# A change to a kernel

A Trainium2 kernel in raw Bass. Each change is traced through the code before it is run; then its result is given, and at the end why.

## The inputs

From the reference program:

~~~python
kernel_name = 'mk_decoder_preln_d1_seqx_r4_0616a1'
~~~

The reference program's inputs, by name, type and shape:

~~~text
x: float32 [32, 128, 512]
ctx_2048: float32 [32, 128, 512]
L0_attn_Wq: float32 [512, 512]
L0_attn_Wk: float32 [512, 512]
L0_attn_Wv: float32 [512, 512]
L0_attn_Wo: float32 [512, 512]
L0_attn_lq1: float32 [16]
L0_attn_lk1: float32 [16]
L0_attn_lq2: float32 [16]
L0_attn_lk2: float32 [16]
L0_xattn_Wq: float32 [128, 128]
L0_xattn_bq: float32 [128]
L0_xattn_Wk: float32 [128, 128]
L0_xattn_bk: float32 [128]
L0_xattn_Wv: float32 [128, 128]
L0_xattn_bv: float32 [128]
L0_xattn_Wo: float32 [128, 128]
L0_xattn_bo: float32 [128]
L0_ffn_gate_w: float32 [512, 32]
L0_ffn_w_gate: float32 [32, 512, 352]
L0_ffn_w_up: float32 [32, 512, 352]
L0_ffn_w_down: float32 [32, 352, 512]
L0_ffn_sw_gate: float32 [512, 704]
L0_ffn_sw_up: float32 [512, 704]
L0_ffn_sw_down: float32 [704, 512]
~~~

## The kernel

This version passes the check below. Parts that the changes do not touch are left out, as marked.

~~~python
# ... lines 1 to 3 stand in the diff
from concourse import mybir
from contextlib import ExitStack
NB = 32
BLK = 256
NBLK = 127
ROOM = 4096
NROW = 32 * ROOM
LAMBDA_INIT = 0.8 - 0.6 * math.exp(-0.3 * 12)
BIG = 3.0e38
C_ID, C_TRI, C_ONE, C_SEL, C_COS, C_SIN, C_MSK, C_AB, C_BI = 0, 128, 256, 384, 512, 1024, 1536, 1664, 1667
C_BA = C_BI + 1
# ... lines 15 to 22 stand in the diff
NX, NO, NC = 3, 4, 4
RE, X_SV, X_SG, X_TOK = 80, 0, 32, 64
NTOK = NB * 128
FAR = 1.0e6
f32, f32r, bf16, i32 = mybir.dt.float32, mybir.dt.float32r, mybir.dt.bfloat16, mybir.dt.int32
ALU, ACT, AX = mybir.AluOpType, mybir.ActivationFunctionType, mybir.AxisListType
def weave(rounds, *gens):
    count = [0] * len(gens)
    for k in range(1, rounds + 1):
        for i, (g, n) in enumerate(gens):
            while count[i] * rounds < k * (n or rounds):
                count[i] += 1
                next(g, None)
    for g, n in gens:
        if n is None:
            drain(g)
# ... lines 39 to 41 left out
def chain(*gens):
    for g in gens:
        yield from g
def rest(n):
    for _ in range(n):
        yield
def none(*_):
    return iter(())
def first_part(chain_a, prep, front, attend, tail, post_a, post_b, load_x=none, load_c=none, zero=none):
    for b in range(4):
        load_x(b)
    load_c(0)
# ... lines 54 to 72 stand in the diff
ITEMS = ([("s", n, s, s) for n in range(PRE) for s in range(2)] +
         [("m", b, i, b + 2) for b in range(NBLK) for i in range(2)] +
         [("s", n, s, NBLK + 2 + s) for n in range(PRE, NB) for s in range(2)])
# ... lines 76 to 78 left out
        self.last = {}
# ... lines 80 to 121 left out
def second_part(land, split, fetch, s1, s2, s3, s4, table, places):
# ... lines 123 to 145 left out
    for n in range(N + 1):
# ... lines 147 to 165 left out
        if n < N:
# ... lines 167 to 173 left out
            s2(n)
        for _ in range(3):
            next(spl, None)
        if n >= 1:
# ... lines 178 to 189 stand in the diff
    top = ExitStack()
    with top:
        def sb(stack, name, shape, dt=f32):
            return stack.enter_context(nc.sbuf_tensor(name, shape, dt))
        S = {n: top.enter_context(nc.semaphore("s_" + n)) for n in SIGNALS}
        XS = nc.dram_tensor("xs_sorted", (NROW, 512), f32, kind="Internal").ap()
        XE = nc.dram_tensor("xs_beside", (NROW, RE), f32, kind="Internal").ap()
        ps = top.enter_context(nc.psum_tensor("ps", [128, 8 * 512], f32))
        def bank(i, a=0, b=512):
            return ps[:, i * 512 + a:i * 512 + b]
        XN = nc.dram_tensor("x_normed", (NB, 128, 512), f32, kind="Internal").ap()
        AC = [nc.dram_tensor("sum_%d" % q, (NTOK + 128, 512), f32, kind="Internal").ap() for q in range(2)]
        CST = sb(top, "CST", [128, C_N])
# ... lines 203 to 209 left out
        ax = ExitStack()
        XB = sb(ax, "XB", [128, NXB, 512])
        WA = sb(ax, "WA", [128, 4, 4, 512])
        WX = sb(ax, "WX", [128, 4, 128])
        WV = sb(ax, "WV", [128, 256])
        WO = sb(ax, "WO", [128, 2, 128])
        BX = sb(ax, "BX", [128, 7])
        GW = sb(ax, "GW", [128, 4, 32])
# ... lines 218 to 228 stand in the diff
        neglam = sb(ax, "neglam", [128, 1])
        zrows = [XS[ROOM * x_:ROOM * x_ + BLK, :].rearrange("(p i) d -> p (i d)", i=2) for x_ in range(32)]
# ... lines 231 to 236 left out
        qA = sb(ax, "qA", [128, 4, 128])
        qB = sb(ax, "qB", [128, 4, 128])
        kT = sb(ax, "kT", [128, 4, 128])
        vA = sb(ax, "vA", [128, 512])
        nm = sb(ax, "nm", [128, 8])
        nb4 = sb(ax, "nb4", [128, 8])
        PA = sb(ax, "PA", [128, 8, 128])
        SU = sb(ax, "SU", [128, 32])
# ... lines 245 to 250 left out
        SQ = sb(ax, "SQ", [128, 16, 32])
        MS = sb(ax, "MS", [128, 16])
        MR = sb(ax, "MR", [128, 16])
        oT = sb(ax, "oT", [128, 4, 128])
# ... lines 255 to 257 left out
        T1 = sb(ax, "T1", [128, 2, 512])
        HI = sb(ax, "HI", [128, 2, 2, 512], f32r)
        LO = sb(ax, "LO", [128, 2, 2, 512], f32r)
        vh = sb(ax, "vh", [128, 2, 4, 8, 32])
        NM = sb(ax, "NM", [128, 4, 4])
        NT = sb(ax, "NT", [4, 512], f32r)
        ox = sb(ax, "ox", [128, 512])
        rc = sb(ax, "rc", [128, 16, 32])
# ... lines 266 to 268 left out
        x3 = sb(ax, "x3", [128, 2, 512])
# ... lines 270 to 309 left out
        YO = sb(mo, "YO", [128, NO, 512])
# ... lines 311 to 328 stand in the diff
                    m = pe.transpose(bank(b, 128 * c, 128 * c + 128), src(c), ident)
                return m
            def chain_a(b):
# ... lines 332 to 340 left out
                def proj(bk, w):
                    for ct in range(4):
                        for c in range(4):
                            m = pe.matmul(bank(bk, 128 * ct, 128 * ct + 128),
                                          WA[:, w, c, 128 * ct:128 * ct + 128], xT[:, c, :],
# ... lines 346 to 378 stand in the diff
                def turned(u):
                    pe.wait_ge(S["v_aw"], 4 * b + u + 1)
                    if u:
                        pe.wait_ge(S["v_o"], 4 * b + u)
# ... lines 383 to 414 left out
                pe.wait_ge(S["v_on"], b + 1)
                on = SQ[:, :, :].rearrange("p h d -> p (h d)")
                turn(lambda c: on[:, 128 * c:128 * c + 128], 0).then_inc(S["p_oT"], 1)
# ... lines 418 to 426 stand in the diff
                yield
                yield
                d = b % 2
                for kq in range(2):
                    src = cx[:, d, :] if kq == 0 else xm[:, :]
                    if kq == 0:
# ... lines 433 to 517 stand in the diff
                yield
                yield
# ... lines 520 to 526 stand in the diff
                m.then_inc(S["p_su"], 1)
# ... lines 528 to 541 stand in the diff
                yield
            def post_b(b):
                yield
# ... lines 545 to 555 stand in the diff
                yield
                yield
                yield
# ... lines 559 to 565 stand in the diff
                yield
# ... lines 567 to 579 stand in the diff
                return pe.matmul(out_, lh(1), rh(0), start=False, stop=last)
# ... lines 581 to 594 left out
            def s2(n):
# ... lines 596 to 649 left out
        def _(act):
            def chain_a(b):
# ... lines 652 to 657 left out
                act.activation(xT[:, :, :], bank(0), ACT.Copy).then_inc(S["a_xT"], 1)
                yield
                yield
                yield
# ... lines 662 to 671 stand in the diff
                    act.wait_ge(S["p_pv"], 4 * b)
                act.activation(vA[:, :], bank(0), ACT.Copy).then_inc(S["a_vA"], 1)
                def exps(u, part):
                    if part == 0:
                        act.wait_ge(S["v_nb"], 4 * b + u + 1)
# ... lines 677 to 683 stand in the diff
                def turned(u):
                    act.wait_ge(S["p_aw"], 4 * b + u + 1)
                    if 4 * b + u:
                        act.wait_ge(S["p_pv"], 4 * b + u)
# ... lines 688 to 720 left out
            def prep(b):
# ... lines 722 to 724 left out
                for kq in range(2):
                    yield
                    yield
# ... lines 728 to 779 stand in the diff
                yield
# ... lines 781 to 856 left out
        def _(dve):
# ... lines 858 to 866 left out
            def chain_a(b):
# ... lines 868 to 876 left out
                dve.wait_ge(S["a_qA"], b + 1)
# ... lines 878 to 889 stand in the diff
                    dve.tensor_scalar(nb4[:, :], nm[:, :], 0.25, None, ALU.mult).then_inc(S["v_nb"], 1)
                def weigh(u):
                    n = 4 * b + u
                    s1, s2 = SU[:, 8 * u:8 * u + 8:2], SU[:, 8 * u + 1:8 * u + 8:2]
# ... lines 894 to 936 left out
                dve.tensor_reduce(MS[:, :], SQ[:, :, :], AX.X, ALU.add).then_inc(S["v_ms"], 1)
# ... lines 938 to 941 left out
                dve.tensor_tensor(SQ[:, :, :], OA[:, :, :], MR[:, :].unsqueeze(2).broadcast_to([128, 16, 32]),
                                  ALU.mult).then_inc(S["v_on"], 1)
                yield
# ... lines 945 to 951 stand in the diff
                dve.wait_ge(S["v_x1"], b + 1)
                if b:
                    dve.wait_ge(S["p_r"], 4 * b)
                yield from normed(x, xm[:, :], 1, sX, b, "v_nx", "l_nx", "v_xm")
                for kq in range(2):
                    for pm in range(2):
                        w, tab, n = 2 * kq + pm, (C_COS, C_SIN)[pm], 4 * b + 2 * kq + pm + 1
# ... lines 959 to 965 stand in the diff
                    dve.wait_ge(S["v_t"], 4 * b + 2 * kq + 2)
                    dve.tensor_tensor(T1[:, 0, :], T1[:, 0, :], T1[:, 1, :], ALU.add).then_inc(S["v_tt"], 1)
                    yield
                    if kq == 0:
                        yield
# ... lines 971 to 1003 stand in the diff
                yield
                yield
                yield
                dve.wait_ge(S["p_su"], g + 1)
# ... lines 1008 to 1018 left out
                dve.tensor_tensor(on2[:, hh, :], bank(at["rc", g]), ox[:, :], ALU.mult).then_inc(S["v_on2"], 1)
# ... lines 1020 to 1025 left out
                dve.scalar_tensor_tensor(out=x, in0=bank(at["wx", b]), scalar=bo[:, 0:1], in1=x, op0=ALU.add,
                                         op1=ALU.add).then_inc(S["v_x2"], 1)
# ... lines 1028 to 1040 left out
                dve.tensor_copy(LM[:, 0:32], bank(bk, 0, 32)).then_inc(S["v_rt"], 1)
                dve.tensor_scalar(SG[:, :], bank(bk, 0, 32), -1.0, None, ALU.mult).then_inc(S["v_rt"], 1)
                groups = LM[:, 0:32].rearrange("p (g k) -> p g k", k=8)
                dve.wait_ge(S["v_rt"], r0 + 1)
                dve.tensor_reduce(G[:, 0:4], groups, AX.X, ALU.max).then_inc(S["v_rt"], 1)
# ... lines 1046 to 1050 left out
                dve.tensor_scalar(KP[:, :], G2[:, 0:4], -BIG, -1e30, ALU.not_equal, ALU.mult).then_inc(S["v_rt"], 1)
# ... lines 1052 to 1067 left out
                dve.tensor_scalar(SG[:, :], SG[:, :], 1.0, None, ALU.add).then_inc(S["v_rt"], 1)
# ... lines 1069 to 1076 left out
                dve.tensor_scalar(e3[:, d, X_SG:X_SG + 32], SG[:, :], SM[:, 0:1], None, ALU.mult).then_inc(S["v_rt"], 1)
                yield
                dve.wait_ge(S["p_rk"], b + 1)
                dve.tensor_tensor(SV[:, :], bank(at["rk", b], 0, 32), CST[:, C_BA:C_BA + 32],
                                  ALU.add).then_inc(S["v_rt"], 1)
                dve.wait_ge(S["v_rt"], r0 + 13)
                dve.tensor_tensor(e3[:, d, X_SV:X_SV + 32], SV[:, :], M[:, :], ALU.mult).then_inc(S["v_rt"], 1)
# ... lines 1084 to 1090 left out
                    yield
            dve.wait_ge(S["d_cst"], 16)
# ... lines 1093 to 1103 stand in the diff
            dve.wait_ge(S["a_le"], 1)
            dve.tensor_tensor(neglam[:, :], le[:, 1:2], le[:, 0:1], ALU.subtract).then_inc(S["v_lam"], 1)
            dve.wait_ge(S["v_lam"], 3)
            dve.tensor_scalar(neglam[:, :], neglam[:, :], -LAMBDA_INIT, None, ALU.add).then_inc(S["v_lam"], 1)
            dve.memset(G[:, :], BIG)
            dve.memset(LM[:, :], BIG)
            dve.memset(RM[:, :, :], 0.0).then_inc(S["v_pad"], 1)
            dve.wait_ge(S["p_bo"], 1)
            dve.tensor_tensor(bo[:, :], bank(7, 0, 1), BX[:, 6:7], ALU.add).then_inc(S["v_bo"], 1)
# ... lines 1113 to 1119 stand in the diff
                dve.wait_ge(S["d_xs%d" % q], 16 * NB // 2)
                dve.wait_ge(S["d_xn%d" % q], 16 * NB // 2)
# ... lines 1122 to 1267 left out
        def _(pool):
# ... lines 1269 to 1275 left out
            def chain_a(b):
                power(b, 0, sA, "v_na", "l_na")
                for k in range(28):
                    yield
                pool.wait_ge(S["v_ms"], b + 1)
                pool.tensor_scalar(MS[:, :], MS[:, :], 1.0 / 32, 1e-5, ALU.mult, ALU.add).then_inc(S["l_ms"], 1)
                pool.wait_ge(S["l_ms"], 3 * b + 1)
                pool.tensor_tensor(MR[:, :], MS[:, :], mh[:, :], ALU.pow).then_inc(S["l_ms"], 1)
                pool.wait_ge(S["l_ms"], 3 * b + 2)
                pool.tensor_scalar(MR[:, :], MR[:, :], 1.0 - LAMBDA_INIT, None, ALU.mult).then_inc(S["l_ms"], 1)
                yield from rest(7)
            def prep(b):
# ... lines 1288 to 1291 left out
                for kq in range(2):
# ... lines 1293 to 1295 left out
                    pool.wait_ge(S["a_hi"], 2 * b + kq + 1)
                    pool.tensor_tensor(LO[:, d, kq, :], T1[:, 0, :], HI[:, d, kq, :].bitcast(f32),
                                       ALU.subtract).then_inc(S["l_lo"], 1)
                    if kq == 0:
# ... lines 1300 to 1308 stand in the diff
                yield from rest(3)
            def post_b(b):
                d = b % 2
                power(b, 2, ST3[:, b, :], "v_n3", "l_n3")
# ... lines 1313 to 1347 left out
            def added(n):
# ... lines 1349 to 1354 left out
                if r == 1:
                    for e in range(PRE):
                        name, count = C.stored(e)
# ... lines 1358 to 1370 left out
            def s4(n):
                kind, a, i, k = ITEMS[n]
                if kind == "m":
                    added(n)
                    if C.row[n] == C.rows - 1:
                        for o in range(len(C.outs) - 2, len(C.outs)):
                            name, count = C.stored(o)
# ... lines 1378 to 1386 left out
        def _(sp):
            def load_x(b):
                if b >= NXB:
                    sp.wait_ge(S["v_x3"], b - NXB + 1)
                    sp.wait_ge(S["d_xs%d" % (b % 2)], 16 * ((b - NXB) // 2 + 1))
# ... lines 1392 to 1398 stand in the diff
                sp.wait_ge(S["l_z"], 1)
                for z in zrows:
                    sp.dma_start(z, zt[:, :]).then_inc(S["d_z"], 16)
# ... lines 1402 to 1404 left out
                for i in range(NB // 2):
                    sp.dma_start(AC[1][256 * i:256 * i + 256, :].rearrange("(p i) d -> p (i d)", i=2), zt[:, 0:1024]
                                 ).then_inc(S["d_z"], 16)
                for q in range(2):
                    sp.dma_start(AC[q][NTOK:NTOK + 128, :], zt[:, 0:512]).then_inc(S["d_z"], 16)
# ... lines 1410 to 1425 stand in the diff
                yield
                yield
                sp.wait_ge(S["v_x2"], b + 1)
# ... lines 1429 to 1438 left out
            for n, w in enumerate(("Wq", "Wk", "Wv", "Wo")):
                sp.dma_start(WA[:, n, :, :], I[w].rearrange("(c p) n -> p c n", p=128)).then_inc(S["d_w"], 16)
            sp.dma_start(WX[:, :, :], I["wx"]).then_inc(S["d_w"], 16)
            sp.dma_start(WV[:, :], I["wv"]).then_inc(S["d_w"], 16)
            sp.dma_start(WO[:, :, :], I["wo"]).then_inc(S["d_w"], 16)
# ... lines 1444 to 1453 stand in the diff
            def land(k):
                q, w = k % 2, SETS[k]
                if k >= 2:
                    sp.wait_ge(S["a_sp"], 6 * (k - 1))
                    sp.wait_ge(S["v_sp"], 6 * (k - 1))
                done = S["d_wt%d" % q]
# ... lines 1460 to 1512 left out
def constants():
    c = np.zeros((128, C_N), np.float32)
    p = np.arange(128)
    c[:, C_ID:C_ID + 128] = np.eye(128)
    c[:, C_TRI:C_TRI + 128] = p[:, None] < p[None, :]
    c[:, C_ONE:C_ONE + 128] = 1.0
    c[:, C_SEL:C_SEL + 128] = p[:, None] == (p[None, :] // 32) * 32 + 16
    inv = (np.float32(1.0) / np.float32(10000.0) ** (np.arange(0, 16, 2, dtype=np.float32) / np.float32(16))
           ).astype(np.float32)
    pos = (np.arange(512, dtype=np.float32)[:, None] * inv[None, :]).astype(np.float32)
    cos, sin = np.cos(pos).astype(np.float32), np.sin(pos).astype(np.float32)
    for r in range(128):
        d = r % 16
        c[r, C_COS:C_COS + 512] = cos[:, d % 8]
        c[r, C_SIN:C_SIN + 512] = -sin[:, d % 8] if d < 8 else sin[:, d % 8]
    c[:, C_MSK:C_MSK + 128] = np.where(p[None, :] > p[:, None], -1e30, 0.0)
    c[:, C_AB] = p % 32 < 16
    c[:, C_AB + 1] = p % 32 >= 16
    c[16, C_AB + 2] = 1.0
    c[:, C_BI] = p
# ... lines 1533 to 1545 stand in the diff
    Wk, Wq = g["L0_xattn_Wk"], g["L0_xattn_Wq"]
    wx = np.zeros((128, 4, 128), np.float32)
    bx = np.zeros((128, 7), np.float32)
    wv = np.zeros((128, 256), np.float32)
    wo = np.zeros((128, 2, 128), np.float32)
    turned = (np.arange(8)[:, None] * 16 + swap[None, :]).ravel()
    for kq, (W, b) in enumerate(((Wk, g["L0_xattn_bk"]), (Wq, g["L0_xattn_bq"]))):
        for pm, r in enumerate((np.arange(128), turned)):
            wx[:, 2 * kq + pm, :] = W[r, :].T
            bx[:, 2 * kq + pm] = b[r]
    for hh in range(2):
        for j in range(4):
            rows = 16 * (4 * hh + j) + np.arange(16)
            wv[:, 128 * hh + 32 * j:128 * hh + 32 * j + 16] = g["L0_xattn_Wv"][rows, :].T
            wo[32 * j:32 * j + 16, hh, :] = g["L0_xattn_Wo"][:, rows].T
# ... lines 1561 to 1567 stand in the diff
        "w_down": g["L0_ffn_w_down"], "sw_gate": g["L0_ffn_sw_gate"], "sw_up": g["L0_ffn_sw_up"],
        "sw_down": g["L0_ffn_sw_down"],
    }
    return {k: np.ascontiguousarray(v) for k, v in a.items()}
# ... lines 1572 to 1583 left out
~~~

## The check

Each version is built for the chip and then run in the instruction-level simulator with its race detector on. The run must end, and the outputs must be finite and agree with the reference within bounds. A version can fail by a data race, a semaphore race, a deadlock, NaN or inf, wrong values, a read of memory that it has not written, or a refusal by the build. The simulator fills memory that was never written with NaN and refuses most reads of bytes that still belong to an earlier tile.

## Change 1, to the kernel above

~~~diff
--- before.py
+++ after.py
@@ -1,3 +1,4 @@
+import itertools
 import math
 import numpy as np
 import concourse.bass as bass
@@ -15,8 +16,6 @@
 C_END = C_BA + 32
 C_N = C_END + 1
 NZ = 64 + NB // 2 + 2
-SPREAD = (0, 0, 1, 1, 0, 0, 1, 0, 1, 0)
-W_KHI, W_KLO, W_QHI, W_QLO = 6, 5, 2, 0
 NXB = 6
 AS = 17
 PRE = 4
@@ -54,19 +53,19 @@
     load_c(1)
     drain(chain_a(0))
     drain(prep(0))
-    weave(36, (chain_a(1), None), (front(0, 0), 18))
+    weave(36, (chain_a(1), None), (front(0, 0), 9))
     zero()
     for b in range(NB):
         ga = chain_a(b + 2) if b + 2 < NB else none()
         more = b + 1 < NB
         weave(20, (chain(tail(b - 1, 1), post_a(b - 1), prep(b + 1) if more else none()) if b else prep(1), None),
-              (chain(rest(4), attend(b, 0)), None), (front(b, 1), 20), (ga, AS))
+              (chain(rest(2), attend(b, 0)), 10), (front(b, 1), 10), (ga, AS))
         if b + 4 < NB:
             load_x(b + 4)
         if b + 2 < NB:
             load_c(b + 2)
         weave(20, (chain(tail(b, 0), post_b(b - 1) if b else none()), None),
-              (chain(rest(3), attend(b, 1)), None), (front(b + 1, 0) if more else none(), 20), (ga, AS))
+              (chain(rest(2), attend(b, 1)), 10), (front(b + 1, 0) if more else none(), 10), (ga, AS))
         drain(ga)
     drain(chain(tail(NB - 1, 1), post_a(NB - 1), post_b(NB - 1)))
 SETS = ["s0", "s1"] + list(range(NBLK)) + ["s0", "s1"]
@@ -178,12 +177,12 @@
             s4(n - 1)
         if n == mid - 1:
             drain(go_split(2))
-SIGNALS = """d_cst d_w d_rt0 d_rt1 d_z d_x0 d_x1 d_x2 d_x3 d_x4 d_x5 d_c0 d_c1 d_nt d_xs0 d_xs1 d_sc0 d_sc1
+SIGNALS = """d_cst d_w d_z d_x0 d_x1 d_x2 d_x3 d_x4 d_x5 d_c0 d_c1 d_nt d_k0 d_k1 d_k2 d_k3 d_q0 d_q1 d_q2 d_q3 d_xs0 d_xs1 d_sc0 d_sc1
 d_xn0 d_xn1 d_xi0 d_xi1 d_xi2 d_ei0 d_ei1 d_ei2 d_wt0 d_wt1 d_e0 d_e1 d_e2 d_e3 d_o0 d_o1 d_o2 d_o3 d_cb0 d_cb1 d_cb2 d_cb3 d_out0 d_out1 d_out2 d_out3
-p_bo p_xT p_q p_k p_v p_s p_aw p_pv p_oT p_wo p_r p_vx p_sp p_tp p_nt p_at p_av p_su p_rc p_wx p_x3 p_g p_rk
+p_bo p_xT p_q p_k p_v p_s p_aw p_pv p_oT p_wo p_r p_vx p_tp p_nt p_at p_av p_su p_rc p_wx p_x3 p_g p_rk
 p_cnt p_acr p_pl p_x p_gu p_h p_y
-a_le a_xT a_qA a_kT a_vA a_e a_awT a_sq a_oT a_hi a_vh a_qs a_px a_ox a_x3 a_sg a_xt a_si a_ht a_sp
-v_idb v_rep v_lam v_bo v_pad v_na v_nx v_n3 v_xn v_xm v_x3 v_qB v_nm v_nb v_cc v_aw v_o v_ms v_on v_x1 v_t v_tt v_ks
+a_le a_xT a_qA a_kT a_vA a_e a_awT a_sq a_oT a_hi a_vh a_px a_ox a_x3 a_sg a_xt a_si a_ht a_sp
+v_idb v_one v_lam v_bo v_pad v_na v_nx v_n3 v_xn v_xm v_x3 v_qB v_nm v_nb v_cc v_aw v_o v_ms v_on v_x1 v_t v_tt
 v_top v_nt v_r16 v_on2 v_x2 v_rt v_m v_si v_tab v_pl v_wr v_xt v_h v_ht v_y v_sp v_sum v_end
 l_mh l_z l_vh l_pad l_na l_nx l_n3 l_ms l_lo l_tk""".split()
 def build(nc, I, out):
@@ -218,11 +217,9 @@
         LQ = sb(ax, "LQ", [128, 4, 16])
         idb = sb(ax, "idb", [128, 128], bf16)
         mkb = sb(ax, "mkb", [128, 4, 128], bf16)
-        REP = sb(ax, "REP", [128, 8, 320], f32r)
-        KS = sb(ax, "KS", [128, 8, 512], f32r)
-        QS = sb(ax, "QS", [128, 8, 512], f32r)
-        PX = sb(ax, "PX", [128, 8, 512])
-        RT = PX[:, 0:2, :]
+        KS = sb(ax, "KS", [128, 2, 4, 512], f32r)
+        QS = sb(ax, "QS", [128, 2, 4, 512], f32r)
+        PX = sb(ax, "PX", [128, 4, 2, 512])
         lm = sb(ax, "lm", [128, 2, 16])
         ls = sb(ax, "ls", [128, 2])
         le = sb(ax, "le", [128, 2])
@@ -311,18 +308,24 @@
         CB = sb(mo, "CB", [128, NC, 2, 512])
         mo.close()
         C = Counts()
-        scores_ps = ps[:, 512:1536].rearrange("p (h k) -> p h k", k=128)
         at = {}
+        def two(key):
+            return ps[:, 512 * at[key]:512 * at[key] + 1024]
+        def scores_of(n):
+            return two(("s", n)).rearrange("p (h k) -> p h k", k=128)
         block = top.enter_context(nc.Block())
         @block.tensor
         def _(pe):
-            ring = {"n": 0, 3: None, 4: None}
-            def take(key, signal, count):
-                ring["n"] += 1
-                bk = at[key] = 3 + ring["n"] % 2
-                if ring[bk]:
-                    pe.wait_ge(*ring[bk])
-                ring[bk] = (S[signal], count)
+            ring = {1: [], 3: [], 5: []}
+            until = {1: 0, 3: 1, 5: 2}
+            taken = itertools.count(3)
+            def take(key, *last, hold=2):
+                bk = min(until, key=until.get)
+                for signal, count in ring[bk]:
+                    pe.wait_ge(S[signal], count)
+                ring[bk] = last
+                until[bk] = next(taken) + hold
+                at[key] = bk
                 return bk
             def turn(src, b):
                 for c in range(4):
@@ -346,33 +349,29 @@
                                           start=(c == 0), stop=(c == 3))
                     return m
                 pe.wait_ge(S["a_xT"], b + 1)
-                if b:
-                    pe.wait_ge(S["v_x1"], b)
-                proj(1, 0).then_inc(S["p_q"], 1)
-                yield
-                if b:
-                    pe.wait_ge(S["a_e"], 4 * b)
-                proj(2, 1).then_inc(S["p_k"], 1)
+                bk = take(("qk", b), ("v_qB", b + 1), ("a_kT", b + 1), hold=10)
+                proj(bk, 0).then_inc(S["p_q"], 1)
+                yield
+                proj(bk + 1, 1).then_inc(S["p_k"], 1)
                 yield
                 for c in range(4):
                     m = pe.matmul(bank(0), xT[:, c, :], WA[:, 2, c, :], start=(c == 0), stop=(c == 3))
                 m.then_inc(S["p_v"], 1)
                 yield
                 def scores(u):
-                    if u:
-                        pe.wait_ge(S["a_e"], 4 * b + u)
-                    else:
+                    if u == 0:
                         pe.wait_ge(S["v_qB"], b + 1)
                         pe.wait_ge(S["a_kT"], b + 1)
+                    bk = take(("s", 4 * b + u), ("a_e", 4 * b + u + 1), hold=12)
                     for r in range(2):
-                        pe.matmul(bank(1 + r), idb[:, :], mkb[:, :, :], start=True, stop=False,
+                        pe.matmul(bank(bk + r), idb[:, :], mkb[:, :, :], start=True, stop=False,
                                   skip_group_check=True)
                     for i in range(2):
                         for hf in range(2):
                             for r in range(2):
                                 q, j, ct = (qB if hf else qA), 2 * (u % 2) + r, 2 * (u // 2) + i
                                 col = i * 256 + hf * 128
-                                m = pe.matmul(bank(1 + r, col, col + 128), q[32 * j:32 * j + 32, ct, :],
+                                m = pe.matmul(bank(bk + r, col, col + 128), q[32 * j:32 * j + 32, ct, :],
                                               kT[32 * j:32 * j + 32, ct, :], start=False,
                                               stop=i == 1 and hf == 1, skip_group_check=True)
                     m.then_inc(S["p_s"], 1)
@@ -418,9 +417,9 @@
                 yield
                 yield
                 pe.wait_ge(S["a_oT"], b + 1)
-                pe.wait_ge(S["a_e"], 4 * b + 4)
+                bk = take(("wo", b), ("v_x1", b + 1), hold=6)
                 for c in range(4):
-                    m = pe.matmul(bank(1), oT[:, c, :], WA[:, 3, c, :], start=(c == 0), stop=(c == 3))
+                    m = pe.matmul(bank(bk), oT[:, c, :], WA[:, 3, c, :], start=(c == 0), stop=(c == 3))
                 m.then_inc(S["p_wo"], 1)
                 yield
             def prep(b):
@@ -433,85 +432,75 @@
                         pe.wait_ge(S["d_c%d" % d], 16 * (b // 2 + 1))
                     else:
                         pe.wait_ge(S["v_xm"], b + 1)
+                    bk = take(("r", 2 * b + kq), ("v_t", 4 * b + 2 * kq + 2), hold=4)
                     for pm in range(2):
-                        n = 4 * b + 2 * kq + pm + 1
-                        bk = take(("r", n), "v_t", n)
-                        pe.matmul(bank(bk), WX[:, 2 * kq + pm, :], src, start=True, stop=True).then_inc(S["p_r"], 1)
+                        pe.matmul(bank(bk + pm), WX[:, 2 * kq + pm, :], src, start=True, stop=True
+                                  ).then_inc(S["p_r"], 1)
                         yield
                     yield
                     if kq == 0:
-                        for s2 in range(2):
-                            n = 2 * b + s2 + 1
-                            bk = take(("vx", n), "a_vh", n)
-                            for i in range(2):
-                                sc = 2 * s2 + i
-                                m = pe.matmul(bank(bk, 256 * i, 256 * i + 256), src[:, 128 * sc:128 * sc + 128],
-                                              WV[:, :], start=True, stop=True)
-                            m.then_inc(S["p_vx"], 1)
-                            yield
+                        bk = take(("vx", b), ("a_vh", b + 1), hold=6)
+                        for sc in range(4):
+                            m = pe.matmul(bank(bk + sc // 2, 256 * (sc % 2), 256 * (sc % 2) + 256),
+                                          src[:, 128 * sc:128 * sc + 128], WV[:, :], start=True, stop=True)
+                            if sc == 3:
+                                m.then_inc(S["p_vx"], 1)
+                            if sc % 2:
+                                yield
             def front(b, hh):
                 d, g = b % 2, 2 * b + hh
-                def spread(j, kq):
-                    h = 4 * hh + j
-                    wh, wl = ((W_KHI, W_KLO), (W_QHI, W_QLO))[kq]
-                    pe.wait_ge(S["l_lo"], 2 * b + kq + 1)
-                    bk = take(("sp", g, j, kq), "a_qs" if kq else "v_ks", 4 * g + j + 1)
-                    pe.matmul(bank(bk), REP[:, h, 32 * wh:32 * wh + 128], HI[:, d, kq, :], start=True, stop=False)
-                    pe.matmul(bank(bk), REP[:, h, 32 * wl:32 * wl + 128], LO[:, d, kq, :],
-                              start=False, stop=True).then_inc(S["p_sp"], 1)
-                def top_of(j, qc):
-                    h, n = 4 * hh + j, 16 * g + 4 * j + qc + 1
-                    if qc == 0:
-                        pe.wait_ge(S["v_ks"], 4 * g + j + 1)
-                        pe.wait_ge(S["a_qs"], 4 * g + j + 1)
-                    bk = take(("tp", n), "v_top", n)
-                    pe.matmul(bank(bk), QS[:, h, 128 * qc:128 * qc + 128], KS[:, h, :],
-                              start=True, stop=True).then_inc(S["p_tp"], 1)
-                if g == 0:
-                    pe.wait_ge(S["v_rep"], 8)
-                spread(0, 0)
-                spread(0, 1)
-                yield
-                for j in range(4):
+                for p in range(2):
+                    pp = 2 * hh + p
                     for qc in range(4):
-                        top_of(j, qc)
-                        if j < 3 and qc >= 2:
-                            spread(j + 1, qc - 2)
-                        yield
-                pe.wait_ge(S["v_top"], 16 * g + 16)
-                bk = take(("nt", g), "v_nt", g + 1)
+                        n = 8 * g + 4 * p + qc
+                        if qc == 0:
+                            pe.wait_ge(S["d_k%d" % pp], 96 * (b + 1))
+                            pe.wait_ge(S["d_q%d" % pp], 96 * (b + 1))
+                        bk = take(("tp", n), ("v_top", n + 1))
+                        for i in range(2):
+                            m = pe.matmul(bank(bk + i), QS[64 * i:64 * i + 48, d, pp, 128 * qc:128 * qc + 128],
+                                          KS[64 * i:64 * i + 48, d, pp, :], start=True, stop=True)
+                        m.then_inc(S["p_tp"], 1)
+                        yield
+                pe.wait_ge(S["v_top"], 8 * g + 8)
+                bk = take(("nt", g), ("v_nt", g + 1))
                 for qc in range(4):
                     m = pe.transpose(ps[0:4, bk * 512 + 128 * qc:bk * 512 + 128 * qc + 128], NM[:, qc, :], ident)
                 m.then_inc(S["p_nt"], 1)
                 yield
             later = []
             def apply():
-                b, hh, sc, n = later.pop(0)
-                pe.wait_ge(S["a_px"], n + 4)
+                b, hh, sc = later.pop(0)
+                g = 2 * b + hh
+                pe.wait_ge(S["a_px"], 8 * g + 2 * sc + 2)
                 if sc == 0:
-                    pe.wait_ge(S["a_vh"], 2 * b + 2)
-                    if 2 * b + hh:
-                        pe.wait_ge(S["a_ox"], 2 * b + hh)
+                    pe.wait_ge(S["a_vh"], b + 1)
+                    if g:
+                        pe.wait_ge(S["a_ox"], g)
                     else:
                         pe.wait_ge(S["v_bo"], 1)
                 for j in range(4):
-                    pe.matmul(ps[32 * j:32 * j + 32, 7 * 512:8 * 512], vh[:, b % 2, sc, 4 * hh + j, :],
-                              PX[:, (n + j) % 8, :], start=(sc == 0), stop=(sc == 3),
-                              tile_position=(0, 32 * j)).then_inc(S["p_av"], 1)
+                    m = pe.matmul(ps[32 * j:32 * j + 32, 7 * 512:8 * 512], vh[:, b % 2, sc, 4 * hh + j, :],
+                                  PX[:, (8 * g + 2 * sc + j // 2) % 4, j % 2, :], start=(sc == 0), stop=(sc == 3),
+                                  tile_position=(0, 32 * j))
+                m.then_inc(S["p_av"], 1)
             def attend(b, hh):
+                d, g = b % 2, 2 * b + hh
                 for sc in range(4):
-                    for j in range(4):
-                        h, n = 4 * hh + j, 16 * (2 * b + hh) + 4 * sc + j
-                        if sc == 0 and j == 0:
-                            pe.wait_ge(S["d_nt"], 16 * (2 * b + hh + 1))
-                        if n >= 2:
-                            pe.wait_ge(S["a_px"], n - 1)
-                        pe.matmul(bank(5 + j % 2), KS[:, h, 128 * sc:128 * sc + 128], QS[:, h, :],
-                                  start=True, stop=True).then_inc(S["p_at"], 1)
-                        if sc and j == 1:
+                    for p in range(2):
+                        n, pp = 8 * g + 2 * sc + p, 2 * hh + p
+                        if sc == 0 and p == 0:
+                            pe.wait_ge(S["d_nt"], 32 * (g + 1))
+                        bk = take(("at", n), ("a_px", n + 1))
+                        for i in range(2):
+                            m = pe.matmul(bank(bk + i), KS[64 * i:64 * i + 49, d, pp, 128 * sc:128 * sc + 128],
+                                          QS[64 * i:64 * i + 49, d, pp, :], start=True, stop=True)
+                        m.then_inc(S["p_at"], 1)
+                        if sc and p == 1:
                             apply()
-                        yield
-                    later.append((b, hh, sc, n - 3))
+                        if p == 1:
+                            later.append((b, hh, sc))
+                        yield
             def tail(b, hh):
                 g = 2 * b + hh
                 apply()
@@ -520,7 +509,7 @@
                 yield
                 yield
                 pe.wait_ge(S["a_ox"], g + 1)
-                bk = take(("su", g), "v_r16", 2 * g + 1)
+                bk = take(("su", g), ("v_r16", 2 * g + 1))
                 for c in range(4):
                     m = pe.matmul(bank(bk, 4 * c, 4 * c + 4), ox[:, 128 * c:128 * c + 128],
                                   CST[:, C_SEL:C_SEL + 128:32], start=True, stop=True)
@@ -528,14 +517,14 @@
                 yield
                 yield
                 pe.wait_ge(S["v_r16"], 2 * g + 2)
-                bk = take(("rc", g), "v_on2", g + 1)
+                bk = take(("rc", g), ("v_on2", g + 1))
                 turn(lambda c: rc[:, 4 * c:4 * c + 4, :], bk).then_inc(S["p_rc"], 1)
                 yield
             def post_a(b):
                 yield
                 yield
                 pe.wait_ge(S["v_on2"], 2 * b + 2)
-                bk = take(("wx", b), "v_x2", b + 1)
+                bk = take(("wx", b), ("v_x2", b + 1))
                 for hh in range(2):
                     m = pe.matmul(bank(bk), WO[:, hh, :], on2[:, hh, :], start=(hh == 0), stop=(hh == 1))
                 m.then_inc(S["p_wx"], 1)
@@ -545,11 +534,11 @@
                 yield
                 yield
                 pe.wait_ge(S["v_x3"], b + 1)
-                bk = take(("x3", b), "a_x3", b + 1)
+                bk = take(("x3", b), ("a_x3", b + 1))
                 turn(lambda c: x3[:, b % 2, c:512:4], bk).then_inc(S["p_x3"], 1)
                 yield
                 pe.wait_ge(S["a_x3"], b + 1)
-                bk = take(("g", b), "v_rt", 15 * b + 2)
+                bk = take(("g", b), ("v_rt", 15 * b + 2))
                 for c in range(4):
                     m = pe.matmul(bank(bk, 0, 32), x3T[:, c, :], GW[:, c, :], start=(c == 0), stop=(c == 3))
                 m.then_inc(S["p_g"], 1)
@@ -559,7 +548,7 @@
                 pe.wait_ge(S["v_m"], b + 1)
                 if b == 0:
                     pe.wait_ge(S["v_pad"], 1)
-                bk = take(("rk", b), "v_rt", 15 * b + 13)
+                bk = take(("rk", b), ("v_rt", 15 * b + 13))
                 pe.matmul(bank(bk, 0, 32), CST[:, C_TRI:C_TRI + 128], M[:, :], start=True, stop=False)
                 pe.matmul(bank(bk, 0, 32), CST[:, C_ONE:C_ONE + 128], RM[:, b % 2, :],
                           start=False, stop=True).then_inc(S["p_rk"], 1)
@@ -567,13 +556,13 @@
                 for k in range(6):
                     yield
             pe.wait_ge(S["d_cst"], 16)
-            pe.wait_ge(S["d_w"], 160)
+            pe.wait_ge(S["d_w"], 192)
             for hh in range(2):
                 m = pe.matmul(bank(7, 0, 1), WO[:, hh, :], BX[:, 4 + hh:5 + hh], start=(hh == 0), stop=(hh == 1))
             m.then_inc(S["p_bo"], 1)
             first_part(chain_a, prep, front, attend, tail, post_a, post_b)
             pe.wait_ge(S["v_end"], 1)
-            pe.wait_ge(S["a_px"], 32 * NB)
+            pe.wait_ge(S["a_px"], 16 * NB)
             def three(out_, lh, rh, first, last):
                 pe.matmul(out_, lh(0), rh(0), start=first, stop=False)
                 pe.matmul(out_, lh(0), rh(1), start=False, stop=False)
@@ -662,10 +651,10 @@
                 act.wait_ge(S["p_q"], b + 1)
                 if b:
                     act.wait_ge(S["p_s"], 4 * b)
-                act.activation(qA[:, :, :], bank(1), ACT.Copy, scale=CST[:, C_AB:C_AB + 1]).then_inc(S["a_qA"], 1)
+                act.activation(qA[:, :, :], bank(at["qk", b]), ACT.Copy, scale=CST[:, C_AB:C_AB + 1]).then_inc(S["a_qA"], 1)
                 yield
                 act.wait_ge(S["p_k"], b + 1)
-                act.activation(kT[:, :, :], bank(2), ACT.Copy).then_inc(S["a_kT"], 1)
+                act.activation(kT[:, :, :], bank(at["qk", b] + 1), ACT.Copy).then_inc(S["a_kT"], 1)
                 yield
                 act.wait_ge(S["p_v"], b + 1)
                 if b:
@@ -677,7 +666,7 @@
                         if 4 * b + u:
                             act.wait_ge(S["v_aw"], 4 * b + u)
                     for h in range(4 * part, 4 * part + 4):
-                        e = act.activation(PA[:, h, :], scores_ps[:, h, :], ACT.Exp, bias=nb4[:, h:h + 1], scale=0.25,
+                        e = act.activation(PA[:, h, :], scores_of(4 * b + u)[:, h, :], ACT.Exp, bias=nb4[:, h:h + 1], scale=0.25,
                                            accum_out=SU[:, 8 * u + h:8 * u + h + 1])
                     if part:
                         e.then_inc(S["a_e"], 1)
@@ -728,52 +717,34 @@
                     yield
                     act.wait_ge(S["v_tt"], 2 * b + kq + 1)
                     if b >= 2:
-                        act.wait_ge(S["p_sp"], 16 * (b - 1))
+                        act.wait_ge(S["p_tp"], 16 * (b - 1))
                     act.activation(HI[:, d, kq, :], T1[:, 0, :], ACT.Copy).then_inc(S["a_hi"], 1)
                     if kq == 0:
-                        for s2 in range(2):
-                            n = 2 * b + s2 + 1
-                            act.wait_ge(S["p_vx"], n)
-                            if n == 1:
-                                act.wait_ge(S["l_vh"], 2)
-                            if b >= 2 and s2 == 0:
-                                act.wait_ge(S["p_av"], 32 * (b - 1))
-                            act.activation(
-                                vh[:, d, 2 * s2:2 * s2 + 2, :, 0:16].rearrange("p s h d -> p (s h) d"),
-                                bank(at["vx", n]).rearrange("p (s h) -> p s h", h=32)[:, :, 0:16],
-                                ACT.Copy).then_inc(S["a_vh"], 1)
-                            yield
+                        yield
+                        act.wait_ge(S["p_vx"], b + 1)
+                        if b == 0:
+                            act.wait_ge(S["l_vh"], 2)
+                        if b >= 2:
+                            act.wait_ge(S["p_av"], 8 * (b - 1))
+                        act.activation(vh[:, d, :, :, 0:16].rearrange("p s h d -> p (s h) d"),
+                                       two(("vx", b)).rearrange("p (s h) -> p s h", h=32)[:, :, 0:16],
+                                       ACT.Copy).then_inc(S["a_vh"], 1)
+                        yield
             def front(b, hh):
-                g = 2 * b + hh
-                def spread(j):
-                    act.wait_ge(S["p_sp"], 2 * (4 * g + j) + 2)
-                    if b and j == 0:
-                        act.wait_ge(S["p_at"], 16 * (g - 1))
-                    act.activation(QS[:, 4 * hh + j, :], bank(at["sp", g, j, 1]), ACT.Copy).then_inc(S["a_qs"], 1)
-                spread(0)
-                yield
-                for j in range(4):
-                    for qc in range(4):
-                        if j < 3 and qc == 3:
-                            spread(j + 1)
-                        yield
-                yield
+                yield from rest(9)
             def attend(b, hh):
-                for sc in range(4):
-                    for j in range(4):
-                        n = 16 * (2 * b + hh) + 4 * sc + j
-                        act.wait_ge(S["p_at"], n + 1)
-                        if n >= 8:
-                            act.wait_ge(S["p_av"], n - 7)
-                        elif n == 0:
-                            act.wait_ge(S["v_rep"], 8)
-                        act.activation(PX[:, n % 8, :], bank(5 + j % 2), ACT.Exp, scale=0.25).then_inc(S["a_px"], 1)
-                        yield
+                for k in range(8):
+                    n = 8 * (2 * b + hh) + k
+                    act.wait_ge(S["p_at"], n + 1)
+                    if n >= 4:
+                        act.wait_ge(S["p_av"], (n - 4) // 2 + 1)
+                    act.activation(PX[:, n % 4, :, :], two(("at", n)), ACT.Exp, scale=0.25).then_inc(S["a_px"], 1)
+                    yield
             def tail(b, hh):
                 g = 2 * b + hh
                 yield
                 yield
-                act.wait_ge(S["p_av"], 16 * g + 16)
+                act.wait_ge(S["p_av"], 4 * g + 4)
                 if g:
                     act.wait_ge(S["v_on2"], g)
                 act.activation(ox[:, :], bank(7), ACT.Copy).then_inc(S["a_ox"], 1)
@@ -878,12 +849,12 @@
                 yield
                 if b:
                     dve.wait_ge(S["p_s"], 4 * b)
-                dve.tensor_scalar(qB[:, :, :], bank(1), CST[:, C_AB + 1:C_AB + 2], None, ALU.mult).then_inc(S["v_qB"], 1)
+                dve.tensor_scalar(qB[:, :, :], bank(at["qk", b]), CST[:, C_AB + 1:C_AB + 2], None, ALU.mult).then_inc(S["v_qB"], 1)
                 yield
                 def tops(u):
                     n = 4 * b + u
                     dve.wait_ge(S["p_s"], n + 1)
-                    dve.tensor_reduce(nm[:, :], scores_ps, AX.X, ALU.max, negate=True).then_inc(S["v_nm"], 1)
+                    dve.tensor_reduce(nm[:, :], scores_of(n), AX.X, ALU.max, negate=True).then_inc(S["v_nm"], 1)
                     dve.wait_ge(S["v_nm"], n + 1)
                     if n:
                         dve.wait_ge(S["a_e"], n)
@@ -945,7 +916,7 @@
                 yield
                 yield
                 dve.wait_ge(S["p_wo"], b + 1)
-                dve.tensor_tensor(x, bank(1), x, ALU.add).then_inc(S["v_x1"], 1)
+                dve.tensor_tensor(x, bank(at["wo", b]), x, ALU.add).then_inc(S["v_x1"], 1)
                 yield
             def prep(b):
                 x = XB[:, b % NXB, :]
@@ -959,7 +930,7 @@
                         dve.wait_ge(S["p_r"], n)
                         if pm == 0 and 2 * b + kq:
                             dve.wait_ge(S["l_lo"], 2 * b + kq)
-                        dve.scalar_tensor_tensor(out=T1[:, pm, :], in0=bank(at["r", n]), scalar=BX[:, w:w + 1],
+                        dve.scalar_tensor_tensor(out=T1[:, pm, :], in0=bank(at["r", 2 * b + kq] + pm), scalar=BX[:, w:w + 1],
                                                  in1=CST[:, tab:tab + 512], op0=ALU.add,
                                                  op1=ALU.mult).then_inc(S["v_t"], 1)
                         yield
@@ -971,33 +942,22 @@
                         yield
             def front(b, hh):
                 g = 2 * b + hh
-                def spread(j):
-                    dve.wait_ge(S["p_sp"], 2 * (4 * g + j) + 1)
-                    if b and j == 0:
-                        dve.wait_ge(S["p_at"], 16 * (g - 1))
-                    dve.tensor_scalar(KS[:, 4 * hh + j, :], bank(at["sp", g, j, 0]), CST[:, C_AB + 2:C_AB + 3], None,
-                                      ALU.add).then_inc(S["v_ks"], 1)
-                spread(0)
-                yield
-                for j in range(4):
+                for p in range(2):
                     for qc in range(4):
-                        n = 16 * g + 4 * j + qc + 1
-                        dve.wait_ge(S["p_tp"], n)
-                        if g and j == 0 and qc == 0:
+                        n = 8 * g + 4 * p + qc
+                        dve.wait_ge(S["p_tp"], n + 1)
+                        if g and p == 0 and qc == 0:
                             dve.wait_ge(S["p_nt"], g)
-                        dve.tensor_reduce(NM[:, qc, j:j + 1], bank(at["tp", n]), AX.X, ALU.max,
-                                          negate=True).then_inc(S["v_top"], 1)
-                        if j < 3 and qc == 2:
-                            spread(j + 1)
-                        yield
-                bk = at["nt", g]
+                        dve.tensor_reduce(NM[:, qc, p:4:2], two(("tp", n)).rearrange("p (i k) -> p i k", k=512), AX.X,
+                                          ALU.max, negate=True).then_inc(S["v_top"], 1)
+                        yield
                 dve.wait_ge(S["p_nt"], g + 1)
                 if g:
-                    dve.wait_ge(S["d_nt"], 16 * g)
-                dve.tensor_copy(NT[:, :], ps[0:4, bk * 512:(bk + 1) * 512]).then_inc(S["v_nt"], 1)
+                    dve.wait_ge(S["d_nt"], 32 * g)
+                dve.tensor_copy(NT[:, :], ps[0:4, at["nt", g] * 512:at["nt", g] * 512 + 512]).then_inc(S["v_nt"], 1)
                 yield
             def attend(b, hh):
-                yield from rest(16)
+                yield from rest(8)
             def tail(b, hh):
                 g = 2 * b + hh
                 yield
@@ -1093,11 +1053,9 @@
             dve.tensor_copy(idb[:, :], ident).then_inc(S["v_idb"], 1)
             dve.tensor_copy(mkb[:, :, :], CST[:, C_MSK:C_MSK + 128].unsqueeze(1).broadcast_to([128, 4, 128])
                             ).then_inc(S["v_idb"], 1)
-            for h in range(8):
-                q = h % 2
-                dve.wait_ge(S["d_rt%d" % q], 16 * (h // 2 + 1))
-                dve.tensor_copy(REP[:, h, :], RT[:, q, 0:320]).then_inc(S["v_rep"], 1)
-            dve.wait_ge(S["d_w"], 160)
+            dve.tensor_copy(NT[:, :].rearrange("p (r k) -> p r k", k=128),
+                            CST[0:4, C_ONE:C_ONE + 128].unsqueeze(1).broadcast_to([4, 4, 128])).then_inc(S["v_one"], 1)
+            dve.wait_ge(S["d_w"], 192)
             dve.tensor_tensor(lm[:, :, :], LQ[:, 0:4:2, :], LQ[:, 1:4:2, :], ALU.mult).then_inc(S["v_lam"], 1)
             dve.wait_ge(S["v_lam"], 1)
             dve.tensor_reduce(ls[:, :], lm[:, :, :], AX.X, ALU.add).then_inc(S["v_lam"], 1)
@@ -1113,7 +1071,7 @@
             first_part(chain_a, prep, front, attend, tail, post_a, post_b)
             dve.wait_ge(S["v_rt"], 15 * NB)
             dve.wait_ge(S["p_rk"], NB)
-            dve.wait_ge(S["a_px"], 32 * NB)
+            dve.wait_ge(S["a_px"], 16 * NB)
             dve.wait_ge(S["l_n3"], 3 * NB)
             for q in range(2):
                 dve.wait_ge(S["d_sc%d" % q], 192 * NB // 2)
@@ -1300,9 +1258,9 @@
                         yield
                         yield
             def front(b, hh):
-                yield from rest(18)
+                yield from rest(9)
             def attend(b, hh):
-                yield from rest(16)
+                yield from rest(8)
             def tail(b, hh):
                 yield from rest(7)
             def post_a(b):
@@ -1392,7 +1350,7 @@
                 sp.dma_start(XB[:, b % NXB, :], I["x"][b, :, :]).then_inc(S["d_x%d" % (b % NXB)], 16)
             def load_c(b):
                 if b >= 2:
-                    sp.wait_ge(S["p_vx"], 2 * (b - 1))
+                    sp.wait_ge(S["p_vx"], b - 1)
                     sp.wait_ge(S["p_r"], 4 * (b - 2) + 2)
                 sp.dma_start(cx[:, b % 2, :], I["ctx"][b, :, :]).then_inc(S["d_c%d" % (b % 2)], 16)
             def zero():
@@ -1410,16 +1368,32 @@
             def chain_a(b):
                 yield from rest(35)
             def prep(b):
-                yield from rest(10)
+                d = b % 2
+                def stack(kq):
+                    sp.wait_ge(S["l_lo"], 2 * b + kq + 1)
+                    if b >= 2:
+                        sp.wait_ge(S["p_at"], 16 * (b - 1))
+                    for h in range(8):
+                        done = S["d_%s%d" % ("kq"[kq], h // 2)]
+                        for r in range(3):
+                            part = LO if r == 1 + kq else HI
+                            sp.dma_start((QS if kq else KS)[64 * (h % 2) + 16 * r:64 * (h % 2) + 16 * r + 16, d, h // 2, :]
+                                         .bitcast(f32), part[16 * h:16 * h + 16, d, kq, :].bitcast(f32)
+                                         ).then_inc(done, 16)
+                yield from rest(7)
+                stack(0)
+                yield from rest(3)
+                stack(1)
             def front(b, hh):
                 g = 2 * b + hh
-                yield from rest(17)
+                yield from rest(8)
                 sp.wait_ge(S["v_nt"], g + 1)
-                sp.dma_start(QS[16:17, 4 * hh:4 * hh + 4, :].bitcast(f32), NT[:, :].bitcast(f32)
-                             ).then_inc(S["d_nt"], 16)
+                for i in range(2):
+                    sp.dma_start(QS[64 * i + 48:64 * i + 49, b % 2, 2 * hh:2 * hh + 2, :].bitcast(f32),
+                                 NT[2 * i:2 * i + 2, :].bitcast(f32)).then_inc(S["d_nt"], 16)
                 yield
             def attend(b, hh):
-                yield from rest(16)
+                yield from rest(8)
             def tail(b, hh):
                 yield from rest(7)
             def post_a(b):
@@ -1444,10 +1418,10 @@
             sp.dma_start(BX[:, :], I["bx"]).then_inc(S["d_w"], 16)
             sp.dma_start(GW[:, :, :], I["gate_w"].rearrange("(p c) n -> p c n", c=4)).then_inc(S["d_w"], 16)
             sp.dma_start(LQ[:, :, :], I["lq"].partition_broadcast(128)).then_inc(S["d_w"], 16)
-            for h in range(8):
-                if h >= 2:
-                    sp.wait_ge(S["v_rep"], h - 1)
-                sp.dma_start(RT[:, h % 2, 0:320], I["rep"][:, h, :]).then_inc(S["d_rt%d" % (h % 2)], 16)
+            sp.wait_ge(S["v_one"], 1)
+            for i in range(2):
+                sp.dma_start(KS[64 * i + 48:64 * i + 49, :, :, :].rearrange("p d q t -> p (d q) t").bitcast(f32),
+                             NT[i:i + 1, :].unsqueeze(1).broadcast_to([1, 8, 512]).bitcast(f32)).then_inc(S["d_w"], 16)
             first_part(chain_a, prep, front, attend, tail, post_a, post_b, load_x, load_c, zero)
             sp.wait_ge(S["v_end"], 1)
             sp.wait_ge(S["p_rk"], NB)
@@ -1533,13 +1507,6 @@
     c[:, C_BA:C_BA + 32] = np.arange(32)[None, :] * ROOM + 1
     c[:, C_END] = NTOK + p
     return c
-def spreading():
-    r = np.zeros((128, 8, 320), np.float32)
-    for h in range(8):
-        for n, on in enumerate(SPREAD):
-            for d in range(16 if on else 0):
-                r[16 * h + d, h, 32 * n + d] = 1.0
-    return r
 def laid_out(inputs):
     g = {k: np.asarray(v) for k, v in inputs.items()}
     swap = np.concatenate([np.arange(8, 16), np.arange(0, 8)])
@@ -1561,7 +1528,7 @@
             bx[32 * j:32 * j + 16, 4 + hh] = g["L0_xattn_bv"][rows]
     bx[:, 6] = g["L0_xattn_bo"]
     a = {
-        "x": g["x"], "ctx": g["ctx_2048"], "cst": constants(), "rep": spreading(), "wx": wx, "wv": wv, "wo": wo, "bx": bx,
+        "x": g["x"], "ctx": g["ctx_2048"], "cst": constants(), "wx": wx, "wv": wv, "wo": wo, "bx": bx,
         "Wq": g["L0_attn_Wq"], "Wk": g["L0_attn_Wk"], "Wv": g["L0_attn_Wv"], "Wo": g["L0_attn_Wo"],
         "lq": np.stack([g["L0_attn_lq1"], g["L0_attn_lk1"], g["L0_attn_lq2"], g["L0_attn_lk2"]]),
         "gate_w": g["L0_ffn_gate_w"], "w_gate": g["L0_ffn_w_gate"], "w_up": g["L0_ffn_w_up"],
~~~

### Trace

1. Diff by hunk.
- Imports, constants: `itertools` added; `SPREAD`, `W_*` removed.
- `first_part`: `front` 18/20 steps become 9/10, `attend` 16 become 8.
- `SIGNALS`: `d_rt*`, `p_sp`, `a_qs`, `v_ks`, `v_rep` go; `d_k0..3`, `d_q0..3`, `v_one` come.
- Buffers: `REP`, `RT` go; `KS`, `QS` become [128,2,4,512], `PX` [128,4,2,512].
- PE: `take` hands out pairs 1-2, 3-4, 5-6; `qk`, `s`, `wo`, `at` join; `front`/`attend` work on head pairs.
- ACT, DVE: reads follow `at`; `p_av`, `a_px`, `p_vx`, `a_vh`, `v_top` counts shrink.
- SP: `stack` builds KS/QS by DMA; the NT store is two DMAs; ones rows preset; `d_w` 192.
- Host: `rep` dropped.

2. Space. KS, QS and PX each stay at 4096 fp32 = 16 KiB per partition, and REP (10 KiB) goes. No growth.

3. Data layout. `part = LO if r == 1 + kq else HI` gives K rows hi, lo, hi and Q rows hi, hi, lo over 48 rows, so the product is hi·hi + lo·hi + hi·lo. Head h sits in pair h//2, half h%2. `NM[:, qc, p:4:2]` puts (p, i) in column p+2i; the transpose gives NT row p+2i; `NT[2 * i:2 * i + 2, :]` goes to row 64i+48, pairs 2hh and 2hh+1. K row 48 holds ones from `NT[i:i + 1, :]`. All 49 rows have a writer. `attend` reads row 48 of Q after `d_nt` 32(g+1), two DMAs of 16 each. Values agree.

4. Operands. Row starts 0 and 64 are legal, and the two row halves write different banks, `bank(bk + i)`. The Trainium skill's PSUM page forbids different row tiles in one bank at once; here they never share one, since the next use of the pair waits for `v_top` or `a_px`.

5. Do the setup counts agree? Ten `d_w` DMAs plus two make 12·16 = 192. DVE writes NT, raises `v_one`, SP waits and sends, and DVE waits 192 before `first_part` overwrites NT. Closed by `dve.wait_ge(S["d_w"], 192)`.

6. Pair release. `qk` frees on `v_qB` and `a_kT`; qA's read precedes, since DVE has `dve.wait_ge(S["a_qA"], b + 1)`. `s` frees on `a_e`; the max read precedes through `v_nb`. `r` frees on the second `v_t` of its pair, `vx` on `a_vh` b+1, `at` on `a_px` n+1. Each reader lies under its release. Whether some order of takes blocks PE for ever depends partly on left-out lines of `chain_a`; the printed part shows no cycle.

7. Counts in `attend`. `p_av` rises once per `apply`, 4 per g. ACT at n=4 waits (0)//2+1 = 1, the apply that read slots 0 and 1. At n = 8g' it waits 4g'-1; at n = 8g'+2 it waits 4g', the last apply of the earlier g, which `tail` issues in its first step while `attend` rests 2. vh waits 8(b-1), ox waits 4g+4. The closing 16·NB equals 8·2·32. All agree.

8. KS/QS reuse. `stack` for b>=2 waits `p_at` 16(b-1), the end of attend(b-2,1); the `tp` reads came earlier on PE. HI is rewritten after `p_tp` 16(b-1), and those matmuls wait on all of `d_k0..3` and `d_q0..3` for b-2, so the DMA reads of HI and LO are over. LO follows through `a_hi`. The data is safe.

9. The new semaphores: `S["d_%s%d" % ("kq"[kq], h // 2)]` has a pair index but no parity in b, though the data has d = b%2. Each b adds 6·16 = 96, and PE waits `pe.wait_ge(S["d_k%d" % pp], 96 * (b + 1))`. Can stack(b+1) increment `d_k3` before PE's wait for b is known to be met? The DMA page of the Trainium skill says completion is not FIFO per issuing engine and that two DMAs in flight on one semaphore let a later one fill an earlier one's count.

10. First trip, b=0. stack(0) runs in `drain(prep(0))`, h=6,7 feeding `d_k3` to 96. front(0,0) waits only `d_k0`, `d_k1` and the matching `d_q`. In iteration 0 the first generator is `prep(1)` directly, with no tail in front. `front(0,1)` with 10 of 20 rounds steps at rounds 1, 3, 5, 7, 9: pp=2 is waited at round 1, pp=3 at its fifth step, round 9. PE's prep(1) issues its context matmuls at steps 3 and 4, rounds 3 and 4, before the `d_k3` wait.

11. From there, `p_r` leads to DVE `v_t`, `v_tt`, ACT `a_hi`, pool `l_lo` = 3, then SP's `sp.wait_ge(S["l_lo"], 2 * b + kq + 1)` = 3. `if b >= 2` skips the `p_at` wait at b=1, and ACT's `p_tp` wait is skipped too. Does DVE add an order? Its reduce of pp=3 sits at its own round 9. The inner yields of `normed` are left out, but SP reaches `stack(0)` at step 8 and PE expects `v_xm` at step 8, so `v_tt` appears to come earlier on DVE; only pp=2 reduces precede it. Nothing printed then orders stack(1)'s `d_k3` increments after PE's wait for 96.

12. Is it the same later? For b=1, tail and post_a precede prep(2): `tail` has about 7 steps, so PE's first prep matmul lands past round 9, after the `d_k3` wait. A middle trip closes the same way; at b=31 no prep follows. `d_k0` to `d_k2` close by PE order even at b=0. PE order leaves open `d_k3` between batches 0 and 1, and `d_q3` too: its first matmul of kq=1 is at round 8.

13. Weighing. Layout, counts and reuse close. The pair ring is a smaller hang risk that left-out lines keep open. The strongest doubt is step 11: whether increments of batch 1 can also meet the wait for `d_k3` >= 96. It depends on a detector that does not take one queue's completions as ordered and on the unseen yields of `normed`. The forecast is a semaphore race at the start of the run.

Verdict before the run: it fails with a semaphore race (chance of passing: 38 in 100).

### Result

The version passed the check. It also gave the right result on a Trainium2 chip.

## Why change 1 passed

A near version deadlocked:

~~~text
DeadlockException: Deadlock detected!
simulate(): machine quiescent with 17 timeline(s) still parked — deadlock:
  core 0 I-1112: parked on SemWait { wait: SyncWait { sync_type: semaphore, id: 111, ant_name: Some("s_d_nt"), wait_mode: sem_ge_imm, wait_value: Some(160), wait_reg: None }, receive_overhead_ns: 12 }
  core 0 I-27536: parked on SemWait { wait: SyncWait { sync_type: semaphore, id: 164, ant_name: Some("s_p_at"), wait_mode: sem_ge_imm, wait_value: Some(33), wait_reg: None }, receive_overhead_ns: 4 }
[cut]
~~~

From that version to this one:

~~~diff
--- before.py
+++ after.py
@@ -1351,5 +1351,5 @@
             def load_c(b):
                 if b >= 2:
-                    sp.wait_ge(S["p_vx"], 2 * (b - 1))
+                    sp.wait_ge(S["p_vx"], b - 1)
                     sp.wait_ge(S["p_r"], 4 * (b - 2) + 2)
                 sp.dma_start(cx[:, b % 2, :], I["ctx"][b, :, :]).then_inc(S["d_c%d" % (b % 2)], 16)
~~~

The change makes `m.then_inc(S["p_vx"], 1)` fire once per batch instead of twice, so every wait on `p_vx` had to be rescaled. The easiest to miss is in `load_c`. Slot `cx[:, b % 2, :]` was last read by prep(b-2), whose increment brings `p_vx` to b-1, and `sp.wait_ge(S["p_vx"], b - 1)` asks exactly that.

The near version kept `2 * (b - 1)`. load_c(2) asks 2, which prep(0) and prep(1) supply. load_c(3) asks 4, but it is called in iteration b=1, when only prep(0) to prep(2) have been issued: 3. The fourth increment belongs to prep(3), which needs the context row that load_c(3) would load. SP stops there, before front(2,0)'s NT store.

The message fits: `d_nt` at 160 is 32·(4+1), PE's wait in attend for g=4, and `p_at` at 33 is 8·4+1, ACT's first wait for the same g. SP's own wait is not in the printed part of the message, so its place is read from the code. The rule is from the code: a wait whose count needs work that its own queue must release behind that wait never ends.

The trace in hindsight. Step 1 noted that the `p_vx` count shrinks, yet no later step visited `load_c`. `sp.wait_ge(S["p_vx"], b - 1)` against one increment per prep would have closed the place where the near version failed.

Step 13 went wrong as a forecast. Step 13 expected the detector to report `d_k3` because batch 1's DMAs can also raise it; the run reported nothing. The passing version still has that arrangement. No printed wait found here orders batch 1's `stack(0)` call after PE's `96 * (b + 1)` wait on `d_k3` for b=0. Why the detector accepts it is not shown. A skill-page warning was taken as a likely detector failure. Batch 0's copies are issued far earlier.

Steps 7 and 8 recount correctly.

To carry over. When a change merges two increments of a semaphore into one, recompute every wait on that semaphore, those in load helpers on other engines included, and check for each call, not only the first that waits (`load_c(2)` passes, `load_c(3)` does not), that the count asked can be reached before the waiting queue must move on.
